# A change to a kernel

A Trainium2 kernel in raw Bass. Each change is traced through the code before it is run; then its result is given, and at the end why.

## The inputs

From the reference program:

~~~python
kernel_name = 'mk_cond_seq_d2_seqx_r2_d04e05'
~~~

The reference program's inputs, by name, type and shape:

~~~text
x: float32 [2, 2048, 512]
itok_B_34_63: int32 [2]
fside_Bx16xSxS_0: float32 [2, 16, 2048, 2048]
condB_theta: float32 [2]
condB_phi: float32 [2]
mask_Bx1xSxS_bk0: bool [2, 1, 2048, 2048]
L0_cond_W_ada: float32 [512, 1024]
L0_cond_b_ada: float32 [1024]
L0_cond_Wq: float32 [512, 512]
L0_cond_bq: float32 [512]
L0_cond_Wk: float32 [512, 512]
L0_cond_bk: float32 [512]
L0_cond_Wv: float32 [512, 512]
L0_cond_bv: float32 [512]
L0_cond_Wo: float32 [512, 512]
L0_cond_bo: float32 [512]
L0_cond_W1: float32 [512, 2048]
L0_cond_b1: float32 [2048]
L0_cond_W2: float32 [2048, 512]
L0_cond_b2: float32 [512]
L0_cond_g2: float32 [512]
L0_cond_beta2: float32 [512]
~~~

## The kernel

This version passes the check below.

~~~python
import math
from contextlib import ExitStack
import numpy as np
import concourse.bass as bass
from concourse import mybir
F32 = mybir.dt.float32
F32R = mybir.dt.float32r
BF16 = mybir.dt.bfloat16
U8 = mybir.dt.uint8
I32 = mybir.dt.int32
ALU = mybir.AluOpType
ACT = mybir.ActivationFunctionType
AXIS_X = mybir.AxisListType.X
P = 128
B, S, D, F = 2, 2048, 512, 2048
H = 16
DH = D // H
DB = D // P
FB = F // P
TOK = 512
QT = TOK // P
NS = S // TOK
NU = B * NS
KB = S // P
EPS = 1e-5
MASKED = -3.0e38
QSCALE = 1.0 / math.sqrt(DH)
NUM_STEPS, RESCALE = 100.0, 4000.0
TWO_PI_1 = 6.28125
TWO_PI_2 = float(np.float32(math.floor((2 * math.pi - TWO_PI_1) * 2**21) / 2**21))
TWO_PI_3 = 2 * math.pi - TWO_PI_1 - TWO_PI_2
ROUNDER = 1.5 * 2.0**23
SIN_MAX = 3.1415925
def chain(eng, sem, base):
    count = [0]
    def link(ins):
        count[0] += 1
        ins.then_inc(sem, 1)
        eng.wait_ge(sem, base + count[0])
    link.count = count
    return link
def phase_a(nc, sem, x, timestep, mask, theta, phi, W_ada, b_ada, Wq, bq, Wk, bk, Wv, bv, freqs,
            q_parts, k_parts, v_heads, xm_scratch, pen_scratch, ident, sel4, trig):
    with ExitStack() as ctx:
        def sb(name, shape, dt=F32):
            return ctx.enter_context(nc.sbuf_tensor(name, shape, dt))
        freq = sb("freq", [P, 2])
        t_int = sb("t_int", [P, B], I32)
        t_f32 = sb("t_f32", [P, B])
        angle = sb("angle", [P, 16])
        quarter = sb("quarter", [P, 16])
        turns = sb("turns", [P, 16])
        emb_sig = sb("emb_sig", [P, 8])
        emb_act = sb("emb_act", [P, 8])
        emb_wide = sb("emb_wide", [P, 8, P])
        w_ada = sb("w_ada", [P, DB, 2 * D])
        b_ada_all = sb("b_ada_all", [P, 2 * D])
        scale1 = sb("scale1", [P, B, D])
        shift = sb("shift", [P, B, D])
        wk = sb("wk", [P, DB, D])
        wq = sb("wq", [P, DB, D])
        wv = sb("wv", [P, DB, D])
        bq_col = sb("bq_col", [P, DB])
        bk_col = sb("bk_col", [P, DB])
        bv_all = sb("bv_all", [P, D])
        eps_a = sb("eps_a", [P, 1])
        xin = sb("xin", [P, QT, D])
        stats = sb("stats", [P, QT, 6])
        mean_var = sb("mean_var", [P, QT, 2])
        std = sb("std", [P, QT])
        rstd = sb("rstd", [P, QT])
        xm = sb("xm", [P, QT, D])
        xT = sb("xT", [P, DB, TOK])
        mask_in = sb("mask_in", [P, QT, S], U8)
        pen = sb("pen", [P, QT, S], BF16)
        exact = sb("exact", [P, 2, TOK])
        part_hi = sb("part_hi", [P, 4, TOK], F32R)
        part_lo = sb("part_lo", [P, 4, TOK], F32R)
        v_out = sb("v_out", [P, 4, D])
        bankT = [ctx.enter_context(nc.psum_tensor(f"a_T{i}", [P, TOK], F32)) for i in range(4)]
        bankG = [ctx.enter_context(nc.psum_tensor(f"a_G{i}", [P, TOK], F32)) for i in range(4)]
        const_ready = sem("const_ready")
        small_in = sem("small_in")
        w_ada_in = sem("w_ada_in")
        w_in = sem("w_in")
        a_chain = sem("a_chain")
        angles_ready = sem("angles_ready")
        sines_ready = sem("sines_ready")
        emb_ready = sem("emb_ready")
        ada_ready = sem("ada_ready")
        ada_used = sem("ada_used")
        x_in = sem("x_in")
        x_used = sem("x_used")
        var_ready = sem("var_ready")
        std_ready = sem("std_ready")
        ln_chain = sem("ln_chain")
        xm_ready = sem("xm_ready")
        xm_stored = sem("xm_stored")
        xt_psum = sem("xt_psum")
        xt_ready = sem("xt_ready")
        proj_ready = sem("proj_ready")
        proj_used = sem("proj_used")
        part_chain = sem("part_chain")
        staged = sem("staged")
        stored = [sem(f"stored{i}") for i in range(4)]
        mask_ld = sem("mask_ld")
        pen_ready = sem("pen_ready")
        pen_stored = sem("pen_stored")
        NG = 3 * DB
        STORES = 2 * 32 + 16
        block = ctx.enter_context(nc.Block())
        @block.gpsimd
        def _(pool):
            nc.gpsimd.memset(ident[:], 0.0).then_inc(const_ready, 1)
            nc.gpsimd.memset(sel4[:], 0.0).then_inc(const_ready, 1)
            pool.wait_ge(const_ready, 2)
            nc.gpsimd.affine_select(out=ident[:], in_=ident[:], compare_op=ALU.not_equal, fill=1.0,
                                    base=0, pattern=[[-1, P]], channel_multiplier=1).then_inc(const_ready, 1)
            for j in range(4):
                pool.wait_ge(const_ready, 3 + j)
                nc.gpsimd.affine_select(out=sel4[:], in_=sel4[:], compare_op=ALU.not_equal, fill=1.0,
                                        base=-DH * j, pattern=[[-1, DH]], channel_multiplier=1).then_inc(const_ready, 1)
        @block.sync
        def _(sp):
            sp.dma_start(freq[:], freqs.rearrange("(c p) -> p c", p=P), allow_slow_non_contiguous=True).then_inc(small_in, 16)
            sp.dma_start(t_int[:], timestep.rearrange("(o b) -> o b", o=1).to_broadcast([P, B])).then_inc(small_in, 16)
            for b in range(B):
                for c in (8 + b, 12 + b):
                    sp.dma_start(angle[:, c:c + 1], theta[b:b + 1].rearrange("(o b) -> o b", o=1).to_broadcast([P, 1]), allow_slow_non_contiguous=True).then_inc(small_in, 16)
                for c in (10 + b, 14 + b):
                    sp.dma_start(angle[:, c:c + 1], phi[b:b + 1].rearrange("(o b) -> o b", o=1).to_broadcast([P, 1]), allow_slow_non_contiguous=True).then_inc(small_in, 16)
            sp.dma_start(b_ada_all[:], b_ada.rearrange("(o n) -> o n", o=1).to_broadcast([P, 2 * D])).then_inc(small_in, 16)
            sp.dma_start(bq_col[:], bq.rearrange("(c p) -> p c", p=P), allow_slow_non_contiguous=True).then_inc(small_in, 16)
            sp.dma_start(bk_col[:], bk.rearrange("(c p) -> p c", p=P), allow_slow_non_contiguous=True).then_inc(small_in, 16)
            sp.dma_start(bv_all[:], bv.rearrange("(o n) -> o n", o=1).to_broadcast([P, D])).then_inc(small_in, 16)
            sp.dma_start(w_ada[:], W_ada.rearrange("(c p) n -> p c n", p=P)).then_inc(w_ada_in, 16)
            sp.dma_start(wk[:], Wk.rearrange("(c p) n -> p c n", p=P)).then_inc(w_in, 16)
            sp.dma_start(wq[:], Wq.rearrange("(c p) n -> p c n", p=P)).then_inc(w_in, 16)
            sp.dma_start(wv[:], Wv.rearrange("(c p) n -> p c n", p=P)).then_inc(w_in, 16)
            sp.sem_inc(xm_stored, 16)
            sp.sem_inc(pen_stored, 16)
            for i in range(4):
                sp.sem_inc(stored[i], 16)
            with sp.Fori(0, B) as b:
                with sp.Fori(0, NS) as s:
                    u = b * NS + s
                    sp.wait_ge(xm_ready, u + 1)
                    sp.dma_start(xm_scratch[bass.ds(u, 1)].rearrange("u p n -> (u p) n"),
                                 xm[:].rearrange("p t n -> p (t n)")).then_inc(xm_stored, 16)
                    for g in range(NG):
                        if g == 6:
                            sp.wait_ge(pen_ready, u * QT + QT)
                            sp.dma_start(pen_scratch[bass.ds(u, 1)].rearrange("u p n -> (u p) n"),
                                         pen[:].rearrange("p t n -> p (t n)")).then_inc(pen_stored, 16)
                        if g < 2 * DB:
                            sp.wait_ge(staged, u * 2 * DB + g + 1)
                        else:
                            sp.wait_ge(proj_used, u * NG + g + 5)
                        i = g % 4
                        if g < 2 * DB:
                            to = k_parts if g < DB else q_parts
                            for n, part in enumerate((part_hi, part_lo)):
                                sp.dma_start(to[bass.ds(b * 2 + n, 1), i * P:(i + 1) * P, bass.ds(s * TOK, TOK)].rearrange("o r n -> (o r) n"),
                                             part[:, i, :].bitcast(F32)).then_inc(stored[i], 16)
                        else:
                            sp.dma_start(v_heads[bass.ds(b * H, H), :, bass.ds((s * QT + i) * DH, DH)].rearrange("h p d -> p h d"),
                                         v_out[:, i, :].rearrange("p (h d) -> p h d", h=H)).then_inc(stored[i], 16)
            for i in range(4):
                sp.wait_ge(stored[i], 16 + NU * STORES)
            sp.wait_ge(xm_stored, 16 + NU * 16)
            sp.wait_ge(pen_stored, 16 + NU * 16)
        @block.scalar
        def _(act):
            act.wait_ge(angles_ready, 1)
            nc.scalar.activation(trig[:], angle[:], ACT.Sin).then_inc(sines_ready, 1)
            act.wait_ge(sines_ready, 1)
            nc.scalar.activation(emb_sig[:], trig[:, 0:8], ACT.Sigmoid).then_inc(sines_ready, 1)
            act.sem_inc(xt_ready, 4)
            with act.Fori(0, NU) as u:
                act.wait_ge(x_used, u + 1)
                act.dma_start(xin[:].rearrange("p t n -> p t n"),
                              x[bass.ds(u, 1)].rearrange("u (t p) n -> p (u t) n", p=P)).then_inc(x_in, 16)
                act.dma_start(mask_in[:], mask[bass.ds(u, 1)].rearrange("u (t p) n -> p (u t) n", p=P)).then_inc(mask_ld, 16)
                act.wait_ge(var_ready, u + 1)
                nc.scalar.activation(std[:], mean_var[:, :, 1], ACT.Sqrt, bias=eps_a[:]).then_inc(std_ready, 1)
                act.wait_ge(mask_ld, u * 16 + 16)
                act.wait_ge(pen_stored, u * 16 + 16)
                for t in range(QT):
                    nc.scalar.activation(pen[:, t, :], mask_in[:, t, :], ACT.Copy, scale=MASKED).then_inc(pen_ready, 1)
                act.wait_ge(pen_ready, u * QT + QT)
                for c in range(DB):
                    act.wait_ge(xt_psum, u * DB + c + 1 + 4)
                    act.wait_ge(proj_ready, u * NG + 12)
                    nc.scalar.copy(xT[:, c, :], bankT[c][:]).then_inc(xt_ready, 1)
        @block.vector
        def _(dve):
            link = chain(dve, a_chain, 0)
            nc.vector.memset(eps_a[:], EPS)
            nc.vector.memset(quarter[:, 0:4], 0.0)
            nc.vector.memset(quarter[:, 4:8], 0.25)
            nc.vector.memset(quarter[:, 8:12], 0.0)
            link(nc.vector.memset(quarter[:, 12:16], 0.25))
            dve.wait_ge(small_in, 14 * 16)
            link(nc.vector.tensor_copy(t_f32[:], t_int[:]))
            link(nc.vector.tensor_scalar(t_f32[:], t_f32[:], RESCALE / NUM_STEPS, None, ALU.mult))
            for k in range(2):
                for c in range(2):
                    last = nc.vector.tensor_scalar(angle[:, 4 * k + 2 * c:4 * k + 2 * c + 2], t_f32[:], freq[:, c:c + 1], None, ALU.mult)
            link(last)
            link(nc.vector.scalar_tensor_tensor(out=turns[:], in0=angle[:], scalar=1.0 / (2 * math.pi),
                                                in1=quarter[:], op0=ALU.mult, op1=ALU.add))
            link(nc.vector.tensor_scalar(turns[:], turns[:], ROUNDER, ROUNDER, ALU.add, ALU.subtract))
            for part in (TWO_PI_1, TWO_PI_2, TWO_PI_3):
                link(nc.vector.scalar_tensor_tensor(out=angle[:], in0=turns[:], scalar=-part,
                                                    in1=angle[:], op0=ALU.mult, op1=ALU.add))
            link(nc.vector.scalar_tensor_tensor(out=angle[:], in0=quarter[:], scalar=2 * math.pi,
                                                in1=angle[:], op0=ALU.mult, op1=ALU.add))
            nc.vector.tensor_scalar(angle[:], angle[:], SIN_MAX, -SIN_MAX, ALU.min, ALU.max).then_inc(angles_ready, 1)
            dve.wait_ge(sines_ready, 2)
            link(nc.vector.tensor_tensor(emb_act[:], trig[:, 0:8], emb_sig[:], ALU.mult))
            nc.vector.tensor_copy(emb_wide[:], emb_act[:].rearrange("p (c o) -> p c o", o=1).to_broadcast([P, 8, P])).then_inc(emb_ready, 1)
            for b in range(B):
                dve.wait_ge(ada_ready, 2 * b + 1)
                nc.vector.scalar_tensor_tensor(out=scale1[:, b, :], in0=bankG[2 * b][:], scalar=1.0,
                                               in1=b_ada_all[:, 0:D], op0=ALU.add, op1=ALU.add).then_inc(ada_used, 1)
                dve.wait_ge(ada_ready, 2 * b + 2)
                nc.vector.tensor_tensor(shift[:, b, :], bankG[2 * b + 1][:], b_ada_all[:, D:2 * D], ALU.add).then_inc(ada_used, 1)
            dve.sem_inc(x_used, 1)
            dve.sem_inc(proj_used, 4)
            dve.wait_ge(ada_used, 4)
            LN_LINKS, PART_LINKS = 3, 2 * DB
            with dve.Fori(0, B) as b:
                with dve.Fori(0, NS) as s:
                    u = b * NS + s
                    link = chain(dve, ln_chain, u * LN_LINKS)
                    dve.wait_ge(x_in, u * 16 + 16)
                    for t in range(QT):
                        last = nc.vector.bn_stats(stats[:, t, :], xin[:, t, :])
                    link(last)
                    dve.nop(nofuse=True)
                    for t in range(QT):
                        last = nc.vector.bn_aggr(mean_var[:, t, :], stats[:, t, :])
                    last.then_inc(var_ready, 1)
                    dve.wait_ge(std_ready, u + 1)
                    link(nc.vector.reciprocal(rstd[:], std[:]))
                    dve.wait_ge(xt_psum, u * DB + 4)
                    dve.wait_ge(xm_stored, u * 16 + 16)
                    for t in range(QT):
                        last = nc.vector.tensor_scalar(xm[:, t, :], xin[:, t, :], mean_var[:, t, 0:1], rstd[:, t:t + 1], ALU.subtract, ALU.mult)
                    last.then_inc(x_used, 1)
                    dve.wait_ge(x_used, u + 2)
                    for t in range(QT):
                        last = nc.vector.tensor_tensor(xm[:, t, :], xm[:, t, :], scale1[:, bass.ds(b, 1), :].rearrange("p o n -> p (o n)"), ALU.mult)
                    link(last)
                    for t in range(QT):
                        last = nc.vector.tensor_tensor(xm[:, t, :], xm[:, t, :], shift[:, bass.ds(b, 1), :].rearrange("p o n -> p (o n)"), ALU.add)
                    last.then_inc(xm_ready, 1)
                    assert link.count[0] == LN_LINKS
                    link = chain(dve, part_chain, u * PART_LINKS)
                    for g in range(NG):
                        i = g % 4
                        dve.wait_ge(proj_ready, u * NG + g + 1 + 12)
                        dve.wait_ge(stored[i], u * STORES + 32 * (g // 4) + 16)
                        if g < 2 * DB:
                            bias, scale = (bk_col, 1.0) if g < DB else (bq_col, QSCALE)
                            nc.vector.tensor_scalar(exact[:, g % 2, :], bankG[i][:], bias[:, i:i + 1], scale, ALU.add, ALU.mult).then_inc(proj_used, 1)
                            dve.wait_ge(proj_used, u * NG + g + 5)
                            link(nc.vector.tensor_copy(part_hi[:, i, :], exact[:, g % 2, :]))
                            nc.vector.tensor_tensor(part_lo[:, i, :], exact[:, g % 2, :], part_hi[:, i, :].bitcast(F32), ALU.subtract).then_inc(staged, 1)
                        else:
                            nc.vector.tensor_tensor(v_out[:, i, :], bankG[i][:], bv_all[:], ALU.add).then_inc(proj_used, 1)
        @block.tensor
        def _(pe):
            pe.wait_ge(emb_ready, 1)
            pe.wait_ge(w_ada_in, 16)
            for b in range(B):
                for half in range(2):
                    for c in range(DB):
                        last = nc.tensor.matmul(bankG[2 * b + half][:], emb_wide[:, 2 * c + b, :],
                                                w_ada[:, c, half * D:(half + 1) * D], start=(c == 0), stop=(c == DB - 1))
                    last.then_inc(ada_ready, 1)
            pe.sem_inc(xt_psum, 4)
            pe.sem_inc(proj_ready, 12)
            pe.wait_ge(const_ready, 7)
            pe.wait_ge(ada_used, 4)
            pe.wait_ge(w_in, 48)
            with pe.Fori(0, NU) as u:
                pe.wait_ge(xm_ready, u + 1)
                pe.wait_ge(xt_ready, u * DB + 4)
                for c in range(DB):
                    for t in range(QT):
                        last = nc.tensor.transpose(bankT[c][:, t * P:(t + 1) * P], xm[:, t, c * P:(c + 1) * P], ident[:])
                    last.then_inc(xt_psum, 1)
                pe.wait_ge(xt_ready, u * DB + 8)
                for g in range(NG):
                    i = g % 4
                    pe.wait_ge(proj_used, u * NG + g + 1)
                    for c in range(DB):
                        if g < 2 * DB:
                            w = wk if g < DB else wq
                            last = nc.tensor.matmul(bankG[i][:], w[:, c, i * P:(i + 1) * P], xT[:, c, :], start=(c == 0), stop=(c == DB - 1))
                        else:
                            last = nc.tensor.matmul(bankG[i][:], xT[:, c, i * P:(i + 1) * P], wv[:, c, :], start=(c == 0), stop=(c == DB - 1))
                    last.then_inc(proj_ready, 1)
def phase_b(nc, sem, side, q_parts, k_parts, v_heads, pen_scratch, ctx_scratch, ident, sel4):
    R = 8
    CH = 2
    CW = S // CH
    N = 512
    QR = KB // 4
    GROUPS = B * S // (R * P)
    TRIPS = GROUPS * H
    NT = TRIPS * R
    UNITS = TRIPS * 2
    assert R == 2 * QT and QR * P == N
    with ExitStack() as ctx:
        def sb(name, shape, dt=F32):
            return ctx.enter_context(nc.sbuf_tensor(name, shape, dt))
        ring = sb("ring", [P, R, S])
        keys = sb("keys", [P, 2, S], F32R)
        queries = sb("queries", [P, 2, TOK], F32R)
        values = sb("values", [P, 2, KB, DH])
        penb = sb("penb", [P, R, S], BF16)
        probT = sb("probT", [P, 2, KB, TOK])
        max_part = sb("max_part", [P, R, CH])
        neg_max = sb("neg_max", [P, R])
        sums = sb("sums", [P, R])
        all_masked = sb("all_masked", [P, QT])
        total = sb("total", [P, QT])
        recip = sb("recip", [P, 2, QT])
        ctxp = sb("ctxp", [P, TOK])
        ctx_out = sb("ctx_out", [P, 2, QT, DH])
        scores = [ctx.enter_context(nc.psum_tensor(f"scores{i}", [P, CW], F32)) for i in range(CH)]
        bankT = [ctx.enter_context(nc.psum_tensor(f"b_T{i}", [P, N], F32)) for i in range(2)]
        bank_ctx = ctx.enter_context(nc.psum_tensor("bank_ctx", [P, TOK], F32))
        bank_sum = ctx.enter_context(nc.psum_tensor("bank_sum", [P, TOK], F32))
        bias_in = [sem(f"bias_in{i}") for i in range(R)]
        pen_in = [sem(f"pen_in{i}") for i in range(R)]
        k_in = sem("k_in")
        q_in = [sem(f"q_in{i}") for i in range(2)]
        v_in = [sem(f"v_in{i}") for i in range(2)]
        masked = sem("masked")
        scored = sem("scored")
        added = sem("added")
        max_ready = sem("max_ready")
        exp_done = sem("exp_done")
        turned = sem("turned")
        out_act = sem("out_act")
        out_dve = sem("out_dve")
        pv_done = sem("pv_done")
        ctx_copied = sem("ctx_copied")
        ctx_summed = sem("ctx_summed")
        recip_ready = sem("recip_ready")
        ctx_normed = sem("ctx_normed")
        ctx_stored = [sem(f"ctx_stored{i}") for i in range(2)]
        SCORED0, TURNED0, PV0 = 2 * R * CH, 4 * R, 2
        block = ctx.enter_context(nc.Block())
        @block.sync
        def _(sp):
            def load_head(b, pair, h, first):
                it = (b * (GROUPS // B) + pair) * H + h
                for j in range(R):
                    i, hh, qt = it * R + j, j // QT, j % QT
                    sp.wait_ge(turned, i * 4 + 4)
                    sp.dma_start(ring[:, j, :], side[bass.ds(b * H + h, 1), bass.ds((pair * R + j) * P, P), :].rearrange("o q k -> (o q) k")).then_inc(bias_in[j], 16)
                    if first:
                        sp.dma_start(penb[:, j, :], pen_scratch[bass.ds(b * NS + pair * 2 + hh, 1), :, qt * S:(qt + 1) * S].rearrange("o p n -> (o p) n")).then_inc(pen_in[j], 16)
                    if j == 0:
                        sp.wait_ge(scored, it * R * CH + R * CH)
                        for n, part in enumerate((0, 1, 1, 0)):
                            sp.dma_start(keys[DH * n:DH * (n + 1), bass.ds(it % 2, 1), :].rearrange("p o n -> p (o n)").bitcast(F32),
                                         k_parts[bass.ds(b * 2 + part, 1), bass.ds(h * DH, DH), :].rearrange("o d n -> (o d) n")).then_inc(k_in, 16)
                    if qt == 2:
                        sp.wait_ge(scored, it * R * CH + (R + QT * (1 + hh)) * CH)
                        for n, part in enumerate((0, 1, 0, 1)):
                            sp.dma_start(queries[DH * n:DH * (n + 1), hh, :].bitcast(F32),
                                         q_parts[bass.ds(b * 2 + part, 1), bass.ds(h * DH, DH), bass.ds((pair * 2 + hh) * TOK, TOK)].rearrange("o d n -> (o d) n")).then_inc(q_in[hh], 16)
            with sp.Fori(0, B) as b:
                with sp.Fori(0, GROUPS // B) as pair:
                    load_head(b, pair, 0, True)
                    with sp.Fori(1, H) as h:
                        load_head(b, pair, h, False)
            for i in range(2):
                sp.wait_ge(ctx_stored[i], 16 + TRIPS * 16)
        @block.gpsimd
        def _(pool):
            with pool.Fori(0, GROUPS) as g:
                with pool.Fori(0, H) as h:
                    for j in range(R):
                        pool.wait_ge(bias_in[j], (g * H + h) * 16 + 16)
                        pool.wait_ge(pen_in[j], g * 16 + 16)
                        nc.gpsimd.tensor_tensor(ring[:, j, :], ring[:, j, :], penb[:, j, :], ALU.add).then_inc(masked, 1)
        def known(v):
            return isinstance(v, int)
        def live(number, count):
            return not known(number) or 0 <= number < count
        def need(eng, s, v):
            if not known(v) or v > 0:
                eng.wait_ge(s, v)
        def trips(eng, step):
            for j in range(R):
                step(0, j)
            with eng.Fori(1, TRIPS) as it:
                for j in range(R):
                    step(it, j)
            for j in range(R):
                step(TRIPS, j)
        def closing(it, j):
            return it * 2 - 2 if j < QT else it * 2 - 1
        @block.vector
        def _(dve):
            dve.sem_inc(ctx_normed, 1)
            def copy_quarter(it, j, n):
                t, k = it * R + j - 2, (j - 2) % R
                hh, q = k // QT, k % QT
                if live(t, NT):
                    dve.wait_ge(turned, TURNED0 + t * 4 + n + 1)
                    if q == 0 and n == 2:
                        dve.wait_ge(pv_done, PV0 - 1 + (it * 2 if j == 2 else it * 2 + 1))
                    nc.vector.tensor_copy(probT[:, hh, QR * n:QR * (n + 1), q * P:(q + 1) * P],
                                          bankT[n - 2][:].rearrange("p (c q) -> p c q", c=QR)).then_inc(out_dve, 1)
            def add(it, j, c):
                i = it * R + j
                if live(i, NT):
                    dve.wait_ge(scored, SCORED0 + i * CH + c + 1)
                    if c == 0:
                        dve.wait_ge(masked, i + 1)
                    else:
                        dve.wait_ge(added, i * CH + c)
                    dve.nop(nofuse=True)
                    at = ring[:, j, c * CW:(c + 1) * CW]
                    nc.vector.tensor_tensor_reduce(out=at, in0=scores[c][:], in1=at, scale=1.0,
                                                   scalar=max_part[:, j, c - 1:c] if c else MASKED,
                                                   op0=ALU.add, op1=ALU.max,
                                                   accum_out=max_part[:, j, c:c + 1]).then_inc(added, 1)
            def step(it, j):
                i = it * R + j
                unit, hh = closing(it, j) + 1, 1 if j < QT else 0
                dividing = j % QT == 1 and live(unit, UNITS)
                add(it, j, 0)
                if dividing:
                    nc.vector.tensor_scalar(all_masked[:], neg_max[:, hh * QT:(hh + 1) * QT], 4.0, 0.0, ALU.mult, ALU.mult).then_inc(recip_ready, 1)
                add(it, j, 1)
                if dividing:
                    dve.wait_ge(exp_done, i - 1)
                    dve.wait_ge(recip_ready, unit * 3 + 1)
                    nc.vector.tensor_tensor(total[:], sums[:, hh * QT:(hh + 1) * QT], all_masked[:], ALU.add).then_inc(recip_ready, 1)
                if live(i, NT):
                    dve.wait_ge(added, i * CH + CH)
                    nc.vector.tensor_scalar(neg_max[:, j:j + 1], max_part[:, j, CH - 1:CH], -1.0, None, ALU.mult).then_inc(max_ready, 1)
                copy_quarter(it, j, 2)
                if dividing:
                    dve.wait_ge(recip_ready, unit * 3 + 2)
                    nc.vector.reciprocal(recip[:, hh, :], total[:]).then_inc(recip_ready, 1)
                copy_quarter(it, j, 3)
                if j % QT == 2:
                    unit, hh = closing(it, j), 0 if j < QT else 1
                    if live(unit, UNITS):
                        dve.wait_ge(ctx_summed, unit + 2)
                        dve.wait_ge(recip_ready, unit * 3 + 3)
                        dve.wait_ge(ctx_stored[hh], it * 16)
                        nc.vector.tensor_tensor(ctx_out[:, hh, :, :], bank_sum[:, 0:P].rearrange("p (t d) -> p t d", t=QT),
                                                recip[:, hh, :].rearrange("p (t o) -> p t o", o=1).to_broadcast([P, QT, DH]),
                                                ALU.mult).then_inc(ctx_normed, 1)
            trips(dve, step)
        @block.scalar
        def _(act):
            def load_values(it, hh):
                batch, h = it // (TRIPS // B), it % H
                act.dma_start(values[:, hh, :, :].rearrange("p k d -> p (k d)"),
                              v_heads[bass.ds(batch * H + h, 1)].rearrange("o p n -> (o p) n")).then_inc(v_in[hh], 16)
            act.sem_inc(ctx_stored[0], 16)
            act.sem_inc(ctx_stored[1], 16)
            load_values(0, 0)
            load_values(0, 1)
            def step(it, j):
                i = it * R + j
                if live(i - 1, NT):
                    k = (j - 1) % R
                    act.wait_ge(max_ready, i)
                    nc.scalar.activation(ring[:, k, :], ring[:, k, :], ACT.Exp, bias=neg_max[:, k:k + 1],
                                         accum_out=sums[:, k:k + 1]).then_inc(exp_done, 1)
                if live(i - 2, NT):
                    hh, q = ((j - 2) % R) // QT, (j - 2) % QT
                    for n in (0, 1):
                        act.wait_ge(turned, TURNED0 + (i - 2) * 4 + n + 1)
                        if q == 0 and n == 0:
                            act.wait_ge(pv_done, PV0 - 1 + (it * 2 if j == 2 else it * 2 + 1))
                        nc.scalar.copy(probT[:, hh, QR * n:QR * (n + 1), q * P:(q + 1) * P],
                                       bankT[n][:].rearrange("p (c q) -> p c q", c=QR)).then_inc(out_act, 1)
                if j % QT == 1:
                    unit = closing(it, j)
                    if live(unit, UNITS):
                        act.wait_ge(pv_done, PV0 + unit + 1)
                        act.wait_ge(ctx_summed, unit + 1)
                        nc.scalar.copy(ctxp[:], bank_ctx[:]).then_inc(ctx_copied, 1)
                        if not known(it) or it < TRIPS:
                            load_values(it, 0 if j < QT else 1)
                if j % QT == 3:
                    unit, hh = closing(it, j), 0 if j < QT else 1
                    if live(unit, UNITS):
                        trip = it - 1
                        act.wait_ge(ctx_normed, unit + 2)
                        act.dma_start(ctx_scratch[bass.ds((trip // H) * 2 * H + hh * H + trip % H, 1)].rearrange("o p n -> (o p) n"),
                                      ctx_out[:, hh, :, :].rearrange("p t d -> p (t d)")).then_inc(ctx_stored[hh], 16)
            trips(act, step)
        @block.tensor
        def _(pe):
            pe.sem_inc(scored, SCORED0)
            pe.sem_inc(turned, TURNED0)
            pe.sem_inc(pv_done, PV0)
            pe.sem_inc(ctx_summed, 1)
            def score(it, j, c):
                i, hh, q = it * R + j, j // QT, j % QT
                if live(i, NT):
                    if j == 0 and c == 0:
                        pe.wait_ge(k_in, it * 64 + 64)
                    if q == 0 and c == 0:
                        pe.wait_ge(q_in[hh], it * 64 + 64)
                    need(pe, added, i * CH + c - 1)
                    for n in range(CW // N):
                        last = nc.tensor.matmul(scores[c][:, n * N:(n + 1) * N], queries[:, hh, q * P:(q + 1) * P],
                                                keys[:, bass.ds(it % 2, 1), c * CW + n * N:c * CW + (n + 1) * N].rearrange("p o n -> p (o n)"),
                                                start=True, stop=True)
                    last.then_inc(scored, 1)
            def turn(it, j, n):
                t, slot = it * R + j - 2, (j - 2) % R
                if live(t, NT):
                    if n == 0:
                        pe.wait_ge(exp_done, t + 1)
                    if n < 2:
                        need(pe, out_dve, t * 2 - 1 + n)
                    else:
                        pe.wait_ge(out_act, t * 2 - 1 + n)
                    for c in range(QR):
                        at = (QR * n + c) * P
                        last = nc.tensor.transpose(bankT[n % 2][:, c * P:(c + 1) * P], ring[:, slot, at:at + P], ident[:])
                    last.then_inc(turned, 1)
            def weigh(it, j):
                n = (j - 2) % QT
                unit = it * 2 - 2 if j < 2 else it * 2 - 1 if j < 6 else it * 2
                hh = 1 if 2 <= j < 6 else 0
                if live(unit, UNITS):
                    if n == 0:
                        pe.wait_ge(v_in[hh], it * 16 if j == 2 else it * 16 + 16)
                        need(pe, ctx_copied, unit)
                    pe.wait_ge(out_act if n < 2 else out_dve, (unit * QT + QT - 1) * 2 + n % 2 + 1)
                    for c in range(4):
                        last = nc.tensor.matmul(bank_ctx[DH * c:DH * (c + 1), :], values[:, hh, QR * n + c, :],
                                                probT[:, hh, QR * n + c, :], start=(n == 0), stop=(n == 3))
                    if n == 3:
                        last.then_inc(pv_done, 1)
            def close(it, j):
                unit = closing(it, j)
                if live(unit, UNITS):
                    pe.wait_ge(ctx_copied, unit + 1)
                    pe.wait_ge(ctx_normed, unit + 1)
                    for t in range(QT):
                        last = nc.tensor.matmul(bank_sum[:, t * DH:(t + 1) * DH], ctxp[:, t * P:(t + 1) * P], sel4[:],
                                                start=True, stop=True)
                    last.then_inc(ctx_summed, 1)
            def step(it, j):
                score(it, j, 0)
                score(it, j, 1)
                turn(it, j, 0)
                turn(it, j, 1)
                if j % QT == 2:
                    close(it, j)
                weigh(it, j)
                turn(it, j, 2)
                turn(it, j, 3)
            trips(pe, step)
def phase_c(nc, sem, ctx_scratch, xm_scratch, Wo, bo, W1, b1, W2, b2, g2, beta2, out, ident, trig):
    with ExitStack() as ctx:
        def sb(name, shape, dt=F32):
            return ctx.enter_context(nc.sbuf_tensor(name, shape, dt))
        wo = sb("wo", [P, DB, D])
        w1 = sb("w1", [P, DB, F])
        w2 = sb("w2", [P, FB, D])
        b1_col = sb("b1_col", [P, FB])
        b1_scaled = sb("b1_scaled", [P, FB])
        bo_all, b2_all, g2_all, beta2_all = (sb(n, [P, D]) for n in ("bo_all", "b2_all", "g2_all", "beta2_all"))
        eps_c = sb("eps_c", [P, 1])
        cosines = sb("cosines", [P, B, 2])
        sines = sb("sines", [P, B, 2])
        ctx_in = sb("ctx_in", [P, QT, H, DH])
        xm_in = sb("xm_in", [P, QT, D])
        ctxT = sb("ctxT", [P, DB, TOK])
        x2 = sb("x2", [P, 2, QT, D])
        stats = sb("stats_c", [P, QT, 6])
        mean_var = sb("mean_var_c", [P, QT, 2])
        std = sb("std_c", [P, QT])
        rstd = sb("rstd_c", [P, QT])
        hn = sb("hn", [P, QT, D])
        hT = sb("hT", [P, 2, DB, TOK])
        gate = sb("gate", [P, 2, TOK])
        hidden = sb("hidden", [P, 4, TOK])
        y = sb("y", [P, QT, D])
        rot_a = sb("rot_a", [P, 2, D])
        rot_b = sb("rot_b", [P, 2, D])
        y_out = sb("y_out", [P, 2, D])
        acc = [ctx.enter_context(nc.psum_tensor(f"c_acc{i}", [P, D], F32)) for i in range(QT)]
        up = [ctx.enter_context(nc.psum_tensor(f"c_up{i}", [P, TOK], F32)) for i in range(2)]
        fore = [ctx.enter_context(nc.psum_tensor(f"c_fore{i}", [P, TOK], F32)) for i in range(2)]
        vec_in = sem("vec_in")
        wo_in, w1_in, w2_in = sem("wo_in"), sem("w1_in"), sem("w2_in")
        consts_ready = sem("consts_ready")
        ctx_ld, xm_ld = sem("ctx_ld"), sem("xm_ld")
        ctx_turned = sem("ctx_turned")
        ctxT_ready = sem("ctxT_ready")
        wo_done = sem("wo_done")
        x2_ready = sem("x2_ready")
        c_chain = sem("c_chain")
        c_var, c_std = sem("c_var"), sem("c_std")
        hn_ready = sem("hn_ready")
        h_turned = sem("h_turned")
        hT_ready = sem("hT_ready")
        up_done = sem("up_done")
        gate_ready = sem("gate_ready")
        hid_ready = sem("hid_ready")
        down_done = sem("down_done")
        acc_read = sem("acc_read")
        rotated = sem("rotated")
        y_ready = sem("y_ready")
        y_stored = [sem(f"y_stored{i}") for i in range(2)]
        block = ctx.enter_context(nc.Block())
        def need(eng, s, v):
            if not isinstance(v, int) or v > 0:
                eng.wait_ge(s, v)
        def of(buffer, u):
            return buffer[:, bass.ds(u % 2, 1)].rearrange("p o t n -> p (o t) n")
        def supertiles(eng, ffn, front):
            for f in range(FB):
                front(0, f)
            with eng.Fori(0, NU - 1) as u:
                for f in range(FB + 2):
                    ffn(u, f)
                    if f < FB:
                        front(u + 1, f)
            for f in range(FB + 2):
                ffn(NU - 1, f)
        @block.sync
        def _(sp):
            def row(v):
                return v.rearrange("(o n) -> o n", o=1).to_broadcast([P, D])
            def load(v):
                need(sp, ctx_turned, v * DB)
                for t in range(QT):
                    sp.dma_start(ctx_in[:, t, :, :],
                                 ctx_scratch[bass.ds(v * H, H), :, t * DH:(t + 1) * DH].rearrange("h p d -> p h d")).then_inc(ctx_ld, 16)
                need(sp, x2_ready, v * QT)
                sp.dma_start(xm_in[:].rearrange("p t n -> p (t n)"),
                             xm_scratch[bass.ds(v, 1)].rearrange("o p n -> (o p) n")).then_inc(xm_ld, 16)
            sp.dma_start(wo[:], Wo.rearrange("(c p) n -> p c n", p=P)).then_inc(wo_in, 16)
            load(0)
            for to, v in ((bo_all, bo), (b2_all, b2), (g2_all, g2), (beta2_all, beta2)):
                sp.dma_start(to[:], row(v)).then_inc(vec_in, 16)
            sp.dma_start(b1_col[:], b1.rearrange("(c p) -> p c", p=P), allow_slow_non_contiguous=True).then_inc(vec_in, 16)
            with sp.Fori(1, NU) as v:
                load(v)
        @block.gpsimd
        def _(pool):
            pool.wait_ge(xm_ld, 16)
            for c in range(4):
                pool.dma_start(w1[:, :, c * D:(c + 1) * D], W1.rearrange("(c p) n -> p c n", p=P)[:, :, c * D:(c + 1) * D]).then_inc(w1_in, 16)
            for c in range(4):
                pool.dma_start(w2[:, 4 * c:4 * c + 4, :], W2.rearrange("(c p) n -> p c n", p=P)[:, 4 * c:4 * c + 4, :]).then_inc(w2_in, 16)
            pool.sem_inc(y_ready, 2)
            def finish(u):
                for t in range(QT):
                    pool.wait_ge(rotated, u * QT + t + 1)
                    need(pool, y_stored[t % 2], u * 32 + (t // 2) * 16)
                    nc.gpsimd.tensor_tensor(y_out[:, t % 2, :], rot_a[:, t % 2, :], rot_b[:, t % 2, :], ALU.add).then_inc(y_ready, 1)
                    pool.wait_ge(y_ready, u * QT + t + 3)
                    pool.dma_start(out[bass.ds(u, 1), t * P:(t + 1) * P, :].rearrange("o p n -> (o p) n"),
                                   y_out[:, t % 2, :]).then_inc(y_stored[t % 2], 16)
            finish(0)
            with pool.Fori(1, NU) as u:
                finish(u)
            for i in range(2):
                pool.wait_ge(y_stored[i], NU * QT // 2 * 16)
        @block.scalar
        def _(act):
            def front(v, f):
                if f < DB:
                    act.wait_ge(ctx_turned, v * DB + f + 1)
                    if f == 0:
                        need(act, wo_done, v * QT)
                    nc.scalar.copy(ctxT[:, f, :], fore[f % 2][:]).then_inc(ctxT_ready, 1)
                if f == 9:
                    act.wait_ge(c_var, v + 1)
                    nc.scalar.activation(std[:], mean_var[:, :, 1], ACT.Sqrt, bias=eps_c[:]).then_inc(c_std, 1)
                if f >= FB - DB:
                    c = f - (FB - DB)
                    act.wait_ge(h_turned, v * DB + c + 1)
                    nc.scalar.copy(hT[:, bass.ds(v % 2, 1), c, :].rearrange("p o n -> p (o n)"), fore[c % 2][:]).then_inc(hT_ready, 1)
            def ffn(u, f):
                if f < FB:
                    act.wait_ge(up_done, u * FB + f + 1)
                    act.wait_ge(hid_ready, u * FB + f + 3)
                    nc.scalar.activation(gate[:, f % 2, :], up[f % 2][:], ACT.Sigmoid, scale=1.702,
                                         bias=b1_scaled[:, f:f + 1]).then_inc(gate_ready, 1)
            act.wait_ge(consts_ready, 1)
            supertiles(act, ffn, front)
        @block.vector
        def _(dve):
            LINKS = 6
            def front(v, f):
                def link(ins, n):
                    ins.then_inc(c_chain, 1)
                    dve.wait_ge(c_chain, v * LINKS + n)
                x2_v = of(x2, v)
                if f == 0:
                    dve.wait_ge(xm_ld, v * 16 + 16)
                    for t in range(QT):
                        last = nc.vector.tensor_tensor(xm_in[:, t, :], xm_in[:, t, :], bo_all[:], ALU.add)
                    link(last, 1)
                if 4 <= f < 8:
                    t = f - 4
                    dve.wait_ge(wo_done, v * QT + t + 1)
                    nc.vector.tensor_tensor(x2_v[:, t, :], fore[t % 2][:], xm_in[:, t, :], ALU.add).then_inc(x2_ready, 1)
                if f == 8:
                    dve.wait_ge(x2_ready, v * QT + QT)
                    dve.nop(nofuse=True)
                    for t in range(QT):
                        last = nc.vector.bn_stats(stats[:, t, :], x2_v[:, t, :])
                    link(last, 2)
                    dve.nop(nofuse=True)
                    for t in range(QT):
                        last = nc.vector.bn_aggr(mean_var[:, t, :], stats[:, t, :])
                    last.then_inc(c_var, 1)
                if f == 9:
                    dve.wait_ge(c_std, v + 1)
                    link(nc.vector.reciprocal(rstd[:], std[:]), 3)
                    need(dve, h_turned, v * DB)
                    for t in range(QT):
                        last = nc.vector.tensor_scalar(hn[:, t, :], x2_v[:, t, :], mean_var[:, t, 0:1], rstd[:, t:t + 1], ALU.subtract, ALU.mult)
                    link(last, 4)
                if f == 10:
                    for t in range(QT):
                        last = nc.vector.tensor_tensor(hn[:, t, :], hn[:, t, :], g2_all[:], ALU.mult)
                    link(last, 5)
                    for t in range(QT):
                        last = nc.vector.tensor_tensor(hn[:, t, :], hn[:, t, :], beta2_all[:], ALU.add)
                    last.then_inc(hn_ready, 1)
                if f == 11:
                    for t in range(QT):
                        last = nc.vector.tensor_tensor(x2_v[:, t, :], x2_v[:, t, :], b2_all[:], ALU.add)
                    link(last, LINKS)
            def ffn(u, f):
                if f < FB:
                    dve.wait_ge(gate_ready, u * FB + f + 1)
                    dve.wait_ge(down_done, u * FB + f + 1)
                    nc.vector.scalar_tensor_tensor(out=hidden[:, f % 4, :], in0=up[f % 2][:], scalar=b1_col[:, f:f + 1],
                                                   in1=gate[:, f % 2, :], op0=ALU.add, op1=ALU.mult).then_inc(hid_ready, 1)
                if f == FB + 1:
                    dve.wait_ge(down_done, u * FB + FB + 4)
                    for t in range(QT):
                        nc.vector.tensor_tensor(y[:, t, :], acc[t][:], of(x2, u)[:, t, :], ALU.add).then_inc(acc_read, 1)
                    for t in range(QT):
                        dve.wait_ge(acc_read, u * QT + t + 5)
                        dve.wait_ge(y_ready, u * QT + t + 1)
                        pairs = y[:, t, :].rearrange("p (n k e) -> p n k e", k=2, e=2)
                        to_a = rot_a[:, t % 2, :].rearrange("p (n k e) -> p n k e", k=2, e=2)
                        to_b = rot_b[:, t % 2, :].rearrange("p (n k e) -> p n k e", k=2, e=2)
                        for k in range(2):
                            cos_k = cosines[:, bass.ds(u // NS, 1), k:k + 1].rearrange("p o n -> p (o n)")
                            sin_k = sines[:, bass.ds(u // NS, 1), k:k + 1].rearrange("p o n -> p (o n)")
                            nc.vector.tensor_scalar(to_a[:, :, k, :], pairs[:, :, k, :], cos_k, None, ALU.mult)
                            nc.vector.tensor_scalar(to_b[:, :, k, 0], pairs[:, :, k, 1], sin_k, None, ALU.mult)
                            last = nc.vector.tensor_scalar(to_b[:, :, k, 1], pairs[:, :, k, 0], sin_k, -1.0, ALU.mult, ALU.mult)
                        last.then_inc(rotated, 1)
            nc.vector.memset(eps_c[:], EPS)
            for b in range(B):
                for k in range(2):
                    nc.vector.tensor_copy(sines[:, b, k:k + 1], trig[:, 8 + 2 * k + b:9 + 2 * k + b])
                    nc.vector.tensor_copy(cosines[:, b, k:k + 1], trig[:, 12 + 2 * k + b:13 + 2 * k + b])
            dve.wait_ge(vec_in, 80)
            nc.vector.tensor_scalar(b1_scaled[:], b1_col[:], 1.702, None, ALU.mult).then_inc(consts_ready, 1)
            dve.wait_ge(consts_ready, 1)
            dve.sem_inc(hid_ready, 4)
            dve.sem_inc(acc_read, 4)
            supertiles(dve, ffn, front)
        @block.tensor
        def _(pe):
            def front(v, f):
                if f < DB:
                    if f == 0:
                        pe.wait_ge(ctx_ld, v * 64 + 64)
                    if f < 2:
                        need(pe, hT_ready, v * DB - 1 + f)
                    else:
                        pe.wait_ge(ctxT_ready, v * DB + f - 1)
                    for t in range(QT):
                        last = nc.tensor.transpose(fore[f % 2][:, t * P:(t + 1) * P], ctx_in[:, t, 4 * f:4 * f + 4, :].rearrange("p h d -> p (h d)"), ident[:])
                    last.then_inc(ctx_turned, 1)
                elif f < 8:
                    t = f - 4
                    if t < 2:
                        pe.wait_ge(ctxT_ready, v * DB + DB)
                    else:
                        pe.wait_ge(x2_ready, v * QT + t - 1)
                    for c in range(DB):
                        last = nc.tensor.matmul(fore[t % 2][:], ctxT[:, c, t * P:(t + 1) * P], wo[:, c, :], start=(c == 0), stop=(c == DB - 1))
                    last.then_inc(wo_done, 1)
                elif f >= FB - DB:
                    c = f - (FB - DB)
                    if c == 0:
                        pe.wait_ge(hn_ready, v + 1)
                    if c >= 2:
                        pe.wait_ge(hT_ready, v * DB + c - 1)
                    for t in range(QT):
                        last = nc.tensor.transpose(fore[c % 2][:, t * P:(t + 1) * P], hn[:, t, c * P:(c + 1) * P], ident[:])
                    last.then_inc(h_turned, 1)
            def ffn(u, f):
                if f == 0:
                    pe.wait_ge(hT_ready, u * DB + DB)
                    pe.wait_ge(w1_in, 64)
                if f < FB:
                    pe.wait_ge(hid_ready, u * FB + f + 3)
                    for c in range(DB):
                        last = nc.tensor.matmul(up[f % 2][:], w1[:, c, f * P:(f + 1) * P], hT[:, bass.ds(u % 2, 1), c, :].rearrange("p o n -> p (o n)"),
                                                start=(c == 0), stop=(c == DB - 1))
                    last.then_inc(up_done, 1)
                if f >= 2:
                    k = f - 2
                    pe.wait_ge(hid_ready, u * FB + k + 5)
                    if k == 0:
                        pe.wait_ge(w2_in, 64)
                        pe.wait_ge(acc_read, u * QT + 4)
                    for t in range(QT):
                        last = nc.tensor.matmul(acc[t][:], hidden[:, k % 4, t * P:(t + 1) * P], w2[:, k, :], start=(k == 0), stop=(k == FB - 1))
                    last.then_inc(down_done, 1)
            pe.sem_inc(down_done, 4)
            pe.wait_ge(wo_in, 16)
            supertiles(pe, ffn, front)
def build(nc, a, out):
    q_parts = nc.dram_tensor("q_parts", (B * 2, D, S), F32, kind="Internal").ap()
    k_parts = nc.dram_tensor("k_parts", (B * 2, D, S), F32, kind="Internal").ap()
    v_heads = nc.dram_tensor("v_heads", (B * H, P, KB * DH), F32, kind="Internal").ap()
    xm_scratch = nc.dram_tensor("xm_scratch", (NU, P, QT * D), F32, kind="Internal").ap()
    pen_scratch = nc.dram_tensor("pen_scratch", (NU, P, QT * S), BF16, kind="Internal").ap()
    ctx_scratch = nc.dram_tensor("ctx_scratch", (NU * H, P, QT * DH), F32, kind="Internal").ap()
    with ExitStack() as ctx:
        def sem(name):
            return ctx.enter_context(nc.semaphore(name))
        ident = ctx.enter_context(nc.sbuf_tensor("ident", [P, P], F32))
        sel4 = ctx.enter_context(nc.sbuf_tensor("sel4", [P, DH], F32))
        trig = ctx.enter_context(nc.sbuf_tensor("trig", [P, 16], F32))
        phase_a(nc, sem, a["x"], a["itok_B_34_63"], a["mask_Bx1xSxS_bk0"], a["condB_theta"], a["condB_phi"],
                a["L0_cond_W_ada"], a["L0_cond_b_ada"], a["L0_cond_Wq"], a["L0_cond_bq"], a["L0_cond_Wk"], a["L0_cond_bk"],
                a["L0_cond_Wv"], a["L0_cond_bv"], a["freqs"], q_parts, k_parts, v_heads, xm_scratch, pen_scratch,
                ident, sel4, trig)
        phase_b(nc, sem, a["fside_Bx16xSxS_0"], q_parts, k_parts, v_heads, pen_scratch, ctx_scratch, ident, sel4)
        phase_c(nc, sem, ctx_scratch, xm_scratch, a["L0_cond_Wo"], a["L0_cond_bo"], a["L0_cond_W1"], a["L0_cond_b1"],
                a["L0_cond_W2"], a["L0_cond_b2"], a["L0_cond_g2"], a["L0_cond_beta2"], out, ident, trig)
_VECTORS = ["itok_B_34_63", "condB_theta", "condB_phi"] + ["L0_cond_" + n for n in
            ("W_ada", "b_ada", "Wq", "bq", "Wk", "bk", "Wv", "bv", "Wo", "bo", "W1", "b1", "W2", "b2", "g2", "beta2")]
def kernel(**inputs):
    import numpy as _np
    import concourse.bacc as _bacc
    from concourse import mybir as _mybir
    from concourse.bass_utils import run_bass_kernel_spmd as _run
    nc = _bacc.Bacc("TRN2", target_bir_lowering=False, num_devices=1)
    arrays = {n: _np.ascontiguousarray(inputs[n]) for n in _VECTORS}
    arrays["x"] = _np.ascontiguousarray(inputs["x"]).reshape(NU, TOK, D)
    arrays["fside_Bx16xSxS_0"] = _np.ascontiguousarray(inputs["fside_Bx16xSxS_0"]).reshape(B * H, S, S)
    arrays["mask_Bx1xSxS_bk0"] = _np.ascontiguousarray(inputs["mask_Bx1xSxS_bk0"]).reshape(NU, TOK, S)
    half = D // 2
    arrays["freqs"] = _np.exp(_np.arange(half, dtype=_np.float32) * _np.float32(-math.log(10000.0) / (half - 1)))
    aps = {n: nc.dram_tensor(f"in_{n}", v.shape, _mybir.dt.from_np(v.dtype), kind="ExternalInput").ap() for n, v in arrays.items()}
    out = nc.dram_tensor("out_0", (NU, TOK, D), _mybir.dt.float32, kind="ExternalOutput").ap()
    build(nc, aps, out)
    r = _run(nc, [{f"in_{n}": v for n, v in arrays.items()}], core_ids=[0])
    return r.results[0]["out_0"].reshape(B, S, D)
~~~

## The check

Each version is built for the chip and then run in the instruction-level simulator with its race detector on. The run must end, and the outputs must be finite and agree with the reference within bounds. A version can fail by a data race, a semaphore race, a deadlock, NaN or inf, wrong values, a read of memory that it has not written, or a refusal by the build. The simulator fills memory that was never written with NaN and refuses most reads of bytes that still belong to an earlier tile.

## Change 1, to the kernel above

~~~diff
--- before.py
+++ after.py
@@ -325,8 +325,6 @@
         max_part = sb("max_part", [P, R, CH])
         neg_max = sb("neg_max", [P, R])
         sums = sb("sums", [P, R])
-        all_masked = sb("all_masked", [P, QT])
-        total = sb("total", [P, QT])
         recip = sb("recip", [P, 2, QT])
         ctxp = sb("ctxp", [P, TOK])
         ctx_out = sb("ctx_out", [P, 2, QT, DH])
@@ -429,7 +427,7 @@
                         dve.wait_ge(added, i * CH + c)
                     dve.nop(nofuse=True)
                     at = ring[:, j, c * CW:(c + 1) * CW]
-                    nc.vector.tensor_tensor_reduce(out=at, in0=scores[c][:], in1=at, scale=1.0,
+                    nc.vector.tensor_tensor_reduce(out=at, in0=scores[c][:], in1=at, scale=2.0,
                                                    scalar=max_part[:, j, c - 1:c] if c else MASKED,
                                                    op0=ALU.add, op1=ALU.max,
                                                    accum_out=max_part[:, j, c:c + 1]).then_inc(added, 1)
@@ -438,26 +436,20 @@
                 unit, hh = closing(it, j) + 1, 1 if j < QT else 0
                 dividing = j % QT == 1 and live(unit, UNITS)
                 add(it, j, 0)
-                if dividing:
-                    nc.vector.tensor_scalar(all_masked[:], neg_max[:, hh * QT:(hh + 1) * QT], 4.0, 0.0, ALU.mult, ALU.mult).then_inc(recip_ready, 1)
                 add(it, j, 1)
+                if live(i, NT):
+                    dve.wait_ge(added, i * CH + CH)
+                    nc.vector.tensor_scalar(neg_max[:, j:j + 1], max_part[:, j, CH - 1:CH], -0.5, None, ALU.mult).then_inc(max_ready, 1)
+                copy_quarter(it, j, 2)
                 if dividing:
                     dve.wait_ge(exp_done, i - 1)
-                    dve.wait_ge(recip_ready, unit * 3 + 1)
-                    nc.vector.tensor_tensor(total[:], sums[:, hh * QT:(hh + 1) * QT], all_masked[:], ALU.add).then_inc(recip_ready, 1)
-                if live(i, NT):
-                    dve.wait_ge(added, i * CH + CH)
-                    nc.vector.tensor_scalar(neg_max[:, j:j + 1], max_part[:, j, CH - 1:CH], -1.0, None, ALU.mult).then_inc(max_ready, 1)
-                copy_quarter(it, j, 2)
-                if dividing:
-                    dve.wait_ge(recip_ready, unit * 3 + 2)
-                    nc.vector.reciprocal(recip[:, hh, :], total[:]).then_inc(recip_ready, 1)
+                    nc.vector.reciprocal(recip[:, hh, :], sums[:, hh * QT:(hh + 1) * QT]).then_inc(recip_ready, 1)
                 copy_quarter(it, j, 3)
                 if j % QT == 2:
                     unit, hh = closing(it, j), 0 if j < QT else 1
                     if live(unit, UNITS):
                         dve.wait_ge(ctx_summed, unit + 2)
-                        dve.wait_ge(recip_ready, unit * 3 + 3)
+                        dve.wait_ge(recip_ready, unit + 1)
                         dve.wait_ge(ctx_stored[hh], it * 16)
                         nc.vector.tensor_tensor(ctx_out[:, hh, :, :], bank_sum[:, 0:P].rearrange("p (t d) -> p t d", t=QT),
                                                 recip[:, hh, :].rearrange("p (t o) -> p t o", o=1).to_broadcast([P, QT, DH]),
@@ -478,7 +470,7 @@
                 if live(i - 1, NT):
                     k = (j - 1) % R
                     act.wait_ge(max_ready, i)
-                    nc.scalar.activation(ring[:, k, :], ring[:, k, :], ACT.Exp, bias=neg_max[:, k:k + 1],
+                    nc.scalar.activation(ring[:, k, :], ring[:, k, :], ACT.Exp, bias=neg_max[:, k:k + 1], scale=0.5,
                                          accum_out=sums[:, k:k + 1]).then_inc(exp_done, 1)
                 if live(i - 2, NT):
                     hh, q = ((j - 2) % R) // QT, (j - 2) % QT
~~~

### Trace

1. The hunks in diff order.
 - Hunk 1 drops the SBUF tensors `all_masked` and `total`, each [P, 4] fp32.
 - Hunk 2 sets `scale=2.0` in the `tensor_tensor_reduce` that writes `ring` and `max_part` from the `scores` banks.
 - Hunk 3 removes the two DVE instructions on `all_masked` and `total` with their `recip_ready` increments and waits. It changes the `neg_max` factor from -1.0 to -0.5, moves `neg_max` and `copy_quarter(it, j, 2)` ahead of the `exp_done` wait, and lets `reciprocal` read `sums` directly. The `recip_ready` wait before `ctx_out` becomes `unit + 1`.
 - Hunk 4 adds `scale=0.5` to the Exp activation.

2. Removed names. `all_masked` and `total` appear only in the deleted lines of `step`. No read is left, and space only shrinks.

3. Arithmetic of the doubled scores. Let x = score + side + penalty. With the scale applied to the result of op0, `ring` holds 2x. The first half starts its max from `MASKED` = -3.0e38 and the second from `max_part[:, j, 0:1]`, which is already doubled, so the final `max_part` is 2m. Then `neg_max` = -0.5 * 2m = -m. By the Trainium skill page on ScalarE, ACTIVATE computes func(scale * in + bias), so the result is exp(0.5 * 2x - m) = exp(x - m). Powers of two cost no rounding for ordinary values. That the scale multiplies the op0 result and not `in0` alone is the builder's definition. It is not printed, and the old value 1.0 would have concealed either reading. The three factors 2.0, -0.5 and 0.5 agree only with the first reading.

4. Does doubling overflow? A masked element carries `pen` = -3.0e38 in bf16, and the `ring` entry after the Pool addition is about -3.0e38. Times 2 this is -6.0e38, beyond the fp32 limit of about 3.4e38, so masked entries of `ring` become -inf wherever the mask is set. The running max ignores them: max(-inf, -3.0e38) is finite. In Exp, 0.5 * -inf + finite bias is -inf, and the skill's ScalarE page gives exp of -Inf as 0. So `ring` after Exp is finite, and the transposes and PV matmuls see only 0 and ordinary values. No product 0 * inf and no inf - inf arises in a row with one live key. The -inf does exist in SBUF between `tensor_tensor_reduce` and Exp, and it stays a risk if the run objects to intermediate infinities.

5. A fully masked row. Before, `neg_max` = 3.0e38, times 4 gave inf, times 0 gave NaN, and `total` was NaN. After, the max stays -3.0e38, `neg_max` is 1.5e38 and every exp is 0. The sum is then 0, the reciprocal inf, and 0 * inf is NaN in `ctx_out`. Both versions give NaN for such a row. Since the earlier version has finite passing outputs, no such row reaches the result, so the deleted guard loses nothing for these inputs.

6. Counts of `recip_ready`. A division happens at `j % QT == 1` with unit = closing + 1.
 - it=0, j=1: unit -1, not live. it=0, j=5: unit 0, hh=0, count 1.
 - it=1, j=1: unit 1, hh=1, count 2. it=1, j=2: reads unit 0, waits for 1, met. it=1, j=5: unit 2, count 3. it=1, j=6: reads unit 1, waits for 2, met.
 - Middle trip it=10: j=1 gives unit 19, count 20; j=2 reads unit 18 and waits for 19.
 - it=TRIPS, j=1: unit 2*TRIPS-1, live, count 2*TRIPS. j=5 gives unit UNITS, skipped. j=6 waits for 2*TRIPS, met.
 Only DVE increments this semaphore, so the counts are sound.

7. Does `reciprocal` read complete sums? At it=0, j=5, i=5, `exp_done >= 4` covers tiles 0 to 3, which are `sums[:, 0:4]`, hh=0. At it=1, j=1, i=9, `exp_done >= 8` covers tiles 4 to 7, hh=1. At it=TRIPS, j=1 it asks for NT exps, and ACT step (TRIPS, 0) issues the last one through `live(i - 1, NT)`. The wait stands immediately before the new read.

8. Can ACT overwrite `sums` before the read ends? The deleted `recip_ready` wait used to confirm that read, so the path needs tracing. At it=1, j=1 `reciprocal` reads `sums[:, 4:8]`. The next writer of `sums[:, 4]` is the Exp of tile 12, which waits for `max_ready >= 13`, raised by the `neg_max` instruction of step (1, 4). That instruction is behind `reciprocal` on DVE, with `added` waits on completed later DVE instructions between. The skill's PSUM page gives the VectorE queue as strict FIFO. For hh=0, read at (it, 5), the next writer needs the `max_ready` of (it+1, 0). The overwrite is ordered.

9. `recip` reuse. `recip[:, 1]` is written at (it, 1) and read at (it, 6); its previous read was at (it-1, 6). `recip[:, 0]` is written at (it, 5) and read at (it+1, 2). Each write comes after the previous read on DVE, with `added` waits on completed later DVE instructions between, and each read has a wait on the completion count, so stale same-engine data cannot be read.

10. Does the new order deadlock? The `neg_max` increment now comes before the `exp_done` wait, which frees ACT earlier. `copy_quarter(it, j, 2)` waits for a turn of tile i-2, whose PE side waits for `exp_done >= i-1`, the same value as the division asks for. ACT performs that exp at its step i-1 and needs `max_ready` i-1, raised in DVE step i-2. The moved copy adds no backward edge. At j=5 it has q=3, so the `pv_done` branch is not taken; at j=1, k=7 also gives q=3.

11. The `neg_max` overwrite. `neg_max[:, j]` of the next trip is written after `masked` for that tile. `masked` follows `bias_in[j]`, which follows `turned` of the old tile, which follows its Exp. The reader is finished. The removed `all_masked` read leaves only the Exp as a reader.

12. Operand legality. `reciprocal` has SBUF input and output of [P, 4] fp32. `tensor_tensor_reduce` keeps one PSUM and one SBUF tensor. An immediate activation scale beside a pointer bias is ordinary use.

13. Weighing. Synchronisation and counts close. The riskiest new access is `reciprocal` reading `sums` with no wait of its own behind it; `act.wait_ge(max_ready, i)` closes it through DVE order. The remaining doubts are the transient -inf in `ring`, which Exp turns into 0, and the place of the scale inside the reduce. The forecast is a pass with moderate confidence.

Verdict before the run: it passes the check (chance of passing: 66 in 100).

### Result

The version produced NaN or inf.

~~~text
NonfiniteError: ring has 44032 nonfinite elements, 16.796875%
~~~

## Trying a fix

Step 4 of the trace found this fault. The 262144 elements checked in `ring` are one [P, S] slot; the 44032 nonfinite ones fit masked entries at `pen` = -3.0e38, doubled by `scale=2.0`. The repair must keep the doubled penalty finite, so `MASKED` is halved at its definition.

~~~diff
--- before.py
+++ after.py
@@ -24,5 +24,5 @@
 KB = S // P
 EPS = 1e-5
-MASKED = -3.0e38
+MASKED = -1.5e38
 QSCALE = 1.0 / math.sqrt(DH)
 NUM_STEPS, RESCALE = 100.0, 4000.0
~~~

The doubled masked entries return to about -3.0e38, inside fp32 even after bf16 rounding, and Exp still gives 0. The start value -1.5e38 stays below every doubled live score, so 2.0, -0.5 and 0.5 still cancel. No count or space changes. What remains is a fault hidden by the early stop: the ordering of `sums` against the next Exp without the old `recip_ready` waits. DVE order and the `max_ready` wait cover it, so a pass is likely. Chance of passing: 89 in 100.

The patched version passed the check.

The run confirms that halving `MASKED` clears the nonfinite entries and that the order the change leaves passes this check; the patched version was not run on a chip. The patch cures the fault: the doubled penalty stays finite, no wait is added, and no part of the change is given up. A row with every key masked still ends in a reciprocal of 0, which these inputs do not show to be safe.

## Why change 1 failed

The rule that decides is the check's: NaN or inf fails, and the message applies it to `ring`, a buffer on the way to the output. In the kernel before the change, `scale=1.0` stored the masked sum at about -3.0e38, in range. The change put the doubling before that store and the halving after it, in the Exp. On a chip the values should survive: the ScalarE page of the Trainium skill puts the affine first, then gives 0 for an input of -Inf, and the running max keeps the live value. No chip run was made.

The trace in hindsight. Step 4 computed the failing fact, "beyond the fp32 limit of about 3.4e38, so masked entries of `ring` become -inf", then set it aside because Exp maps it to 0. It kept the risk open in its last sentence, yet step 13 ranked it as a "transient -inf" doubt and forecast a pass. The check lists "NaN or inf" among the failures without limiting it to the outputs, so the fault could be seen before any run.

Step 3 left open whether the scale covers `in0` only. The failing result answers that: doubling only the scores could not overflow.

Step 5's fully masked row was not what failed. It breaks the kernel before the change too, and that kernel's pass shows no such row in these inputs. The `recip_ready`, `sums` and `recip` orders of steps 6 to 10 recount correctly, and the patched version, which keeps them, passed.

To carry over. When a change adds a scale factor that a later instruction undoes, multiply the largest sentinel, here the mask constant, by it at the point of storage. A stored inf can fail this check even if the next instruction, here the Exp that reads it, turns it into 0.
